# A change to a kernel

A Trainium2 kernel in raw Bass. Each change is traced through the code before it is run; then its result is given, and at the end why.

## The inputs

The reference program's inputs, by name, type and shape:

~~~text
x: float32 [8, 256, 128]
ctx_1024: float32 [8, 64, 128]
L0_attn_W_Q: float32 [16, 64, 128]
L0_attn_W_K: float32 [16, 64, 128]
L0_attn_W_V: float32 [16, 64, 128]
L0_attn_W_O: float32 [16, 128, 64]
L0_xattn_Wq: float32 [128, 128]
L0_xattn_bq: float32 [128]
L0_xattn_Wk: float32 [128, 128]
L0_xattn_bk: float32 [128]
L0_xattn_Wv: float32 [128, 128]
L0_xattn_bv: float32 [128]
L0_xattn_Wo: float32 [128, 128]
L0_xattn_bo: float32 [128]
L0_ffn_router_w: float32 [128, 14]
L0_ffn_rms_w: float32 [14, 128]
L0_ffn_w1: float32 [14, 128, 256]
L0_ffn_w2: float32 [14, 256, 128]
L0_ffn_rms_w_s: float32 [2, 128]
L0_ffn_w1_s: float32 [2, 128, 256]
L0_ffn_w2_s: float32 [2, 256, 128]
L1_attn_W_q: float32 [512, 128]
L1_attn_W_k: float32 [512, 128]
L1_attn_W_v: float32 [128, 128]
L1_attn_W_alpha_w: float32 [512, 128]
L1_attn_W_alpha_b: float32 [512]
L1_attn_W_o: float32 [128, 128]
L1_xattn_Wq: float32 [128, 128]
L1_ffn_router_w: float32 [64, 128]
L1_ffn_e_bias: float32 [64]
L1_ffn_Wg: float32 [64, 128, 64]
L1_ffn_Wu: float32 [64, 128, 64]
L1_ffn_Wd: float32 [64, 64, 128]
L1_ffn_SWg: float32 [128, 128]
L1_ffn_SWu: float32 [128, 128]
L1_ffn_SWd: float32 [128, 128]
~~~

## The kernel

This version passes the check below. Parts that the changes do not touch are left out, as marked.

~~~python
import math
from contextlib import ExitStack
import numpy as np
import concourse.bass as bass
from concourse import mybir
from concourse.alu_op_type import AluOpType as ALU
ACT = mybir.ActivationFunctionType
AX = mybir.AxisListType
F32 = mybir.dt.float32
F32R = mybir.dt.float32r
I32 = mybir.dt.int32
U32 = mybir.dt.uint32
F16 = mybir.dt.float16
ds = bass.ds
B, S, D = 8, 256, 128
N = B * S
T = N // 128
SC = 64
CH = 512
NC_ = N // CH
H0, DH = 16, 64
PAIRS = H0 // 2
# ... lines 23 to 33 left out
def decoder_program(nc, a, out):
# ... lines 35 to 38 left out
    ctx = ExitStack()
# ... lines 40 to 63 stand in the diff
        "coef_out": ("split_out1", B * SPLITS // 4 * 16),
# ... lines 65 to 76 left out
        "diag_done": ("q_done", 4),
# ... lines 78 to 83 stand in the diff
    }
    def sem(name):
        name = COUNTS_ON[name][0] if name in COUNTS_ON else name
        if name not in sems:
            sems[name] = ctx.enter_context(nc.semaphore(name))
        return sems[name]
    def on(name, n):
        return COUNTS_ON[name][1] + n
    def sb(name, shape, dt=F32, scope=ctx):
        return scope.enter_context(nc.sbuf_tensor(name, shape, dt))
    with ctx:
        PS = ctx.enter_context(nc.psum_tensor("PS", [128, 8 * CH], F32))
        def bank(n, w=CH, k=1):
            return PS[:, n * CH:n * CH + (k - 1) * CH + w]
        Xp = sb("Xp", [128, (B + 1) * S])
        X = Xp[:, S:].rearrange("p (t d) -> p t d", d=D)
# ... lines 100 to 155 left out
        R = H1 * S
        r0b = [keep[:, n * R:n * R + R] for n in range(2)]
# ... lines 158 to 169 stand in the diff
        Ul = sb("Ul", [128, CH], F32R, sa)
        mn = sb("mn", [128, 2, 4], F32, sa)
        ls = sb("ls", [128, 2, 4], F32, sa)
# ... lines 173 to 179 stand in the diff
        cv = sb("cv", [128, 4, 128], F32, cx)
# ... lines 181 to 184 left out
        wraw.close()
        WR = [sb(f"WR{k}", [128, 2 * HID], F32, sa) for k in range(2)]
        WS = [sb(f"WS{k}", [128, 4 * HID], F32R, sa) for k in range(2)]
        sa.close()
# ... lines 189 to 341 left out
        def scores(par, q):
            r, h = q // 2, q % 2
# ... lines 344 to 352 stand in the diff
            return slice(start, start + n) if isinstance(start, int) else ds(start, n)
# ... lines 354 to 357 left out
        STEPS = 2 * PAIRS
        def tiles(c):
            return range(4 * c, 4 * c + 4)
        def turn(n, c):
            return NC_ * n + c + (B - NC_ if n > 2 else 0)
        def ln_stats(dve, n, c, src=None):
# ... lines 364 to 369 left out
            if n == 1:
                dve.wait_ge(sem("ln_ag"), turn(n, c) + 1)
                dve.tensor_scalar(msx[:, tiles(c).start:tiles(c).stop], mv[:, tiles(c).start:tiles(c).stop, 1],
                                  1.0 + RMS_EPS, RMS_EPS * LN_EPS, ALU.mult, ALU.add)
            ln_shift(dve, turn(n, c), slice(4 * c, 4 * c + 4))
# ... lines 375 to 378 left out
        def ln_factors(pool, n, c):
            cc, k = slice(2 * c, 2 * c + 2) if n == 2 else slice(4 * c, 4 * c + 4), turn(n, c)
# ... lines 381 to 384 left out
        def ln_norm(act, n, c, src=None):
            act.wait_ge(sem("ln_factor"), 2 * turn(n, c) + 2)
# ... lines 387 to 396 left out
        def ln_hi(act, n, c):
            act.wait_ge(sem("ln_T"), turn(n, c) + 1)
            act.activation(XTh[:, c * CH:c * CH + CH], ln_bank(n, c), ACT.Copy).then_inc(sem("ln_hi"), 1)
        def ln_lo(dve, n, c):
            dve.wait_ge(sem("ln_hi"), turn(n, c) + 1)
            dve.tensor_tensor(XTl[:, c * CH:c * CH + CH], ln_bank(n, c), XTh[:, c * CH:c * CH + CH].bitcast(F32),
                              ALU.subtract).then_inc(sem("ln_lo"), 1)
# ... lines 404 to 411 left out
        def half(x, h):
            return x[:, h * HALF:h * HALF + HALF]
        def later(x, h):
            return half(x, h).rearrange("p (h t) -> p h t", t=S)[:, :, 1:]
# ... lines 416 to 425 left out
        def in_turn(first, second, behind):
            for c in range(NC_ + behind):
                if c < NC_:
                    first(c)
                if c >= behind:
# ... lines 431 to 445 stand in the diff
                              ("ebias", ebias), ("wsh", wsh)):
                sp.dma_start(dst[tuple([slice(None)] * len(dst.shape))], a[name]).then_inc(sem("l1_in"), 16)
            flat = lambda x, e: x[cols(e, 1), :, :].rearrange("o p n -> p (o n)")
# ... lines 449 to 454 left out
            def split_out(i, m):
                q, r = m // 3, m % 3
                if r < 2:
                    sp.dma_start(flat(w3s, i * 8 + 2 * q + r), WS[m % 2][:, 0:768].bitcast(F32)).then_inc(sem(f"split_out{m % 2}"), 16)
# ... lines 459 to 465 stand in the diff
                    raw_in(i, m)
# ... lines 467 to 501 left out
            def gates_in(j, s, half):
                for e in range(2):
                    cc = slice(half * 2 * CH, half * 2 * CH + 2 * CH)
                    sp.dma_start(GW[s][64 * e:64 * e + 64, cc],
                                 coef[cols(j * 2 + e, 1), cc].to_broadcast([64, 2 * CH])).then_inc(sem(f"gates_in{s}{half}"), 16)
# ... lines 507 to 520 left out
            def next_gates(j, s, more):
                for half in range(2):
                    sp.wait_ge(sem("fh_done"), j * 4 + 2 * half - 5)
# ... lines 524 to 537 left out
            for r in range(2):
                sp.wait_ge(sem("last_rows"), on("last_rows", 2 * r + 2))
                tt = slice(T - 4 + 2 * r, T - 2 + 2 * r)
# ... lines 541 to 543 left out
        def _(pool):
# ... lines 545 to 559 left out
            pool.affine_select(out=blockones[:, :], in_=blockones[:, :], compare_op=ALU.is_ge, fill=0.0,
# ... lines 561 to 568 stand in the diff
            pool.tensor_tensor(kn[:, :], kn[:, :], neghalf[:, 0:B], ALU.pow).then_inc(sem("ctx_pool"), 1)
            def divide(g, k):
                slot, par = (k - 1) % 4, (k - 1) % 2
                pool.wait_ge(sem("rl_done"), g + 1)
                for r, w in ((0, 128), (1, 256)):
                    v = P[:, slot, 256 * r:256 * r + 2 * w].rearrange("p (h c) -> p h c", h=2)
                    f = rl[:, par, 2 * r:2 * r + 2].rearrange("p (h o) -> p h o", o=1).to_broadcast([128, 2, w])
# ... lines 576 to 580 left out
            def split_rest(i, m, raw, w):
                pool.wait_ge(sem("w_rounded"), i * SPLITS + m + 1)
                pool.tensor_tensor(WS[m % 2][:, w:2 * w], raw, WS[m % 2][:, 0:w].bitcast(F32), ALU.subtract).then_inc(sem("split_done"), 1)
            def split_step(i, k):
# ... lines 585 to 592 left out
                elif r == 2:
                    pool.wait_ge(sem(f"split_out{m % 2}"), i * SPLITS // 2 * 16 + m // 2 * 16)
                    pool.tensor_tensor(WS[m % 2][:, 0:HID].bitcast(F32), WR[m % 2][:, 0:HID],
                                       rw[:, cols(i * 4 + q, 1)].to_broadcast([128, HID]), ALU.mult).then_inc(sem("w_rounded"), 1)
# ... lines 597 to 600 left out
            with pool.Fori(0, B // 2) as i:
                for k in range(STEPS):
# ... lines 603 to 626 left out
            for c in range(NC_):
                cc = slice(4 * c, 4 * c + 4)
                pool.wait_ge(sem("ln_mv"), turn(1, c) + 1)
# ... lines 630 to 708 left out
            halves = (slice(0, 8), slice(8, 16))
# ... lines 710 to 713 left out
            def shared_rest(c):
                pool.wait_ge(sem("sh_hh"), on("sh_hh", c + 1))
                if c >= 2:
                    pool.wait_ge(sem("sh_down"), on("sh_down", c - 1))
                pool.tensor_tensor(FHL[:, c % 2, :], FH[:, c % 2, :], FHH[:, c % 2, :].bitcast(F32), ALU.subtract).then_inc(sem("sh_hl"), 1)
# ... lines 719 to 726 left out
            for h, tt in enumerate(halves):
                pool.wait_ge(sem("f_step"), F_GROUPS + h)
# ... lines 729 to 735 stand in the diff
                early_product(k)
# ... lines 737 to 740 left out
            for h, tt in enumerate(halves):
                pool.wait_ge(sem("f_hi"), h + 1)
                pool.tensor_tensor(GI1[:, tt, 64:128], FM[:, tt, :], GI1[:, tt, 0:64].bitcast(F32), ALU.subtract).then_inc(sem("gates_split"), 1)
# ... lines 744 to 747 left out
        @block.scalar
# ... lines 749 to 769 stand in the diff
                src = bank(2 + b % 2)[:, b // 2 * 128:b // 2 * 128 + 128]
                act.activation(G2[:, b, :], src, ACT.Copy, scale=kn[:, b:b + 1]).then_inc(sem("ctx_act"), 1)
            def exps(g, k):
                par, slot = (k - 1) % 2, (k - 1) % 4
                for q in range(4):
                    c, w = piece(q)
                    act.wait_ge(sem("masked"), g * 4 + q + 1)
                    last = act.activation(P[:, slot, c:c + w], P[:, slot, c:c + w], ACT.Exp, scale=-1.0,
                                          bias=mn[:, par, q:q + 1], accum_out=ls[:, par, q:q + 1])
                last.then_inc(sem("exp_done"), 1)
            with act.Fori(0, B // 2) as i:
                for k in range(STEPS):
                    g = i * STEPS + k
# ... lines 783 to 791 stand in the diff
            in_turn(lambda c: ln_norm(act, 0, c), lambda c: ln_hi(act, 0, c), 1)
# ... lines 793 to 795 left out
            for c in range(NC_):
                act.wait_ge(sem("q_pe"), NC_ + c + 1)
                act.activation(RQ[:, c * CH:c * CH + CH], bank(c), ACT.Ln, scale=float(DX)).then_inc(sem("q_act"), 1)
            for c in range(NC_):
                act.wait_ge(sem("q_act"), NC_ + c + 1)
                act.activation(RQ[:, c * CH:c * CH + CH], RQ[:, c * CH:c * CH + CH], ACT.Exp, scale=-0.5).then_inc(sem("q_act"), 1)
            act.wait_ge(sem("ctx_pe"), CTX_PE["ke_ready"])
            act.activation(kTe[:, :], bank(0), ACT.Copy).then_inc(sem("ctx_act"), 1)
            act.wait_ge(sem("ctx_pe"), CTX_PE["ve_ready"])
            act.activation(vE[:, :, :], bank(1, CH, 2)[0:64, :].rearrange("p (b d) -> p b d", b=B), ACT.Copy).then_inc(sem("ctx_act"), 1)
            act.wait_ge(sem("ctx_pe"), CTX_PE["kk_ready"])
            act.activation(KK[:, :], bank(3), ACT.Copy, scale=1.0 / math.sqrt(D)).then_inc(sem("ctx_act"), 1)
            def scaled_rows(c):
                act.wait_ge(sem("rms"), 2 * c + 2)
                for t in tiles(c):
                    act.activation(XS[:, t, :], X[:, t, :], ACT.Identity, scale=rsx[:, t:t + 1], bias=nbx[:, t:t + 1]).then_inc(sem("xs_done"), 1)
            def scaled_T(c):
                act.wait_ge(sem("ln_T"), NC_ + c + 1)
                act.activation(XTs[:, c * CH:c * CH + CH], bank(c), ACT.Copy).then_inc(sem("ln_hi"), 1)
# ... lines 815 to 823 left out
            def shared_sum(c):
                act.wait_ge(sem("down_done"), 4 * c + 4 if c >= 2 else 8)
                act.activation(OT[:, c * CH:c * CH + CH], bank(c), ACT.Copy).then_inc(sem("sums_out"), 1)
            for n in range(8):
# ... lines 828 to 831 left out
                if n % 2 == 0:
                    act.wait_ge(sem("ln_factor"), 2 * turn(1, n // 2) + 2)
                if n == 4:
                    act.wait_ge(sem("xs_late"), 8)
                for t in (2 * n, 2 * n + 1):
                    act.activation(X[:, t, :], X[:, t, :], ACT.Identity, scale=rs[:, t:t + 1], bias=nb[:, t:t + 1]).then_inc(sem("ln_x"), 1)
            def slot_silu(j):
                act.wait_ge(sem("hs_ready"), on("hs_ready", j + 1))
                if j >= 2:
                    act.wait_ge(sem("ht_ready"), on("ht_ready", j - 1))
                act.activation(hS[j % 2][:, :], slot_h, ACT.Silu).then_inc(sem("hs_done"), 1)
            def slot_out(j):
                act.wait_ge(sem("yt_ready"), on("yt_ready", j + 1))
                if j >= RING:
                    act.wait_ge(sem(f"ys_out{j % RING}"), on(f"ys_out{j % RING}", j // RING * 16))
                act.activation(Y[j % RING][:, :], slot_y, ACT.Copy).then_inc(sem("yt_done"), 1)
# ... lines 848 to 861 left out
            def pair_norm(b):
                act.wait_ge(sem("ln_factor"), 2 * turn(2, b) + 2)
                for t in pair(b):
                    act.activation(X[:, t, :], part(sum2(b), t) if b else X[:, t, :], ACT.Identity, scale=rs[:, t:t + 1], bias=nb[:, t:t + 1]).then_inc(sem("ln_x"), 1)
            def pair_hi(b):
                act.wait_ge(sem("ln_T"), turn(2, b) + 1)
                act.activation(XTh[:, b * S:b * S + S], XT2, ACT.Copy).then_inc(sem("ln_hi"), 1)
            def query_and_decay(t):
# ... lines 870 to 878 left out
                act.activation(QS[:, p, :], QB, ACT.Copy, scale=1.0 / math.sqrt(64)).then_inc(sem("qs_done"), 1)
# ... lines 880 to 925 left out
            for g in range(B):
# ... lines 927 to 942 left out
                act.activation(half(dfb[g % 2], 1), state_input(1), ACT.Abs, scale=2.0).then_inc(sem("abs_done"), 1)
                if g == 0:
                    decay_in(1, bank(3))
            def rows_T(c):
                act.wait_ge(sem("ln_T"), turn(3, c) + 1)
                act.activation(XTf[:, c * CH:c * CH + CH], ln_bank(3, c), ACT.Copy).then_inc(sem("ln_hi"), 1)
# ... lines 949 to 958 left out
            for c in range(NC_):
                act.wait_ge(sem("e_pe"), c + 1)
                act.activation(PE_T[:, c * CH:c * CH + CH], bank(c)[0:64, :], ACT.Copy).then_inc(sem("e_act"), 1)
            in_turn(lambda c: ln_norm(act, 4, c), lambda c: ln_hi(act, 4, c), 1)
            for c in range(NC_):
                act.wait_ge(sem("router_T"), c + 1)
                act.activation(FL[:, c * CH:c * CH + CH], bank(4 + c)[0:64, :], ACT.Copy).then_inc(sem("router_out"), 1)
                if c % 2:
                    h = c // 2
                    act.wait_ge(sem("logits_T"), NC_ + h + 1)
                    act.activation(SCo[:, 8 * h:8 * h + 8, :], bank(4 + h).rearrange("p (t e) -> p t e", e=E1), ACT.Exp,
                                   scale=-1.0).then_inc(sem("f_exp"), 1)
            def early_out(k):
# ... lines 972 to 978 left out
                act.activation(UE[k], bank(5 if k < 14 else 6), ACT.Copy).then_inc(sem("ft_done"), 1)
            for c in range(NC_):
# ... lines 981 to 987 left out
                if c >= 2:
                    act.wait_ge(sem("sh_down"), on("sh_down", c - 1))
                act.activation(FHH[:, c % 2, :], FH[:, c % 2, :], ACT.Copy).then_inc(sem("sh_hh"), 1)
            for h in range(2):
                act.wait_ge(sem("f_step"), F_STEPS - 1 + h)
                act.activation(GI1[:, 8 * h:8 * h + 8, 0:64], FM[:, 8 * h:8 * h + 8, :], ACT.Copy).then_inc(sem("f_hi"), 1)
            for c in range(NC_):
                act.wait_ge(sem("gates_T"), c + 1)
                act.activation(SELT1[:, c * CH:c * CH + CH], bank(GATE_BANKS[c]), ACT.Copy).then_inc(sem("gates_out"), 1)
            def coef_out(c):
                act.wait_ge(sem("gates_T"), NC_ + c + 1)
                act.activation(FL[:, c * CH:c * CH + CH], bank(4 + c % 2 * 2)[0:64, :], ACT.Copy).then_inc(sem("coef_T"), 1)
            def round_f(U, k):
                act.wait_ge(sem("fh_done"), U + 1)
                act.activation(FHH[:, (k - 1) % 4, :], FH[:, (k - 1) % 4, :], ACT.Copy).then_inc(sem("fhh_done"), 1)
            act.wait_ge(sem("sh_down"), on("sh_down", NC_))
# ... lines 1004 to 1016 left out
            def final_sum(c):
                act.wait_ge(sem("fdown_done"), E1 * 2 + 7 + c)
                act.activation(OT1[:, c * CH:c * CH + CH], bank(c), ACT.Copy).then_inc(sem("sums_out"), 1)
# ... lines 1020 to 1027 left out
        def _(dve):
            dve.wait_ge(sem("consts"), 7)
            dve.memset(sel2[:, 64:72].bitcast(F32), 0.0)
            dve.tensor_tensor(sel2[:, 0:64], ident[:, 0:64], ident[:, 64:128], ALU.add).then_inc(sem("sel2_done"), 1)
            dve.tensor_reduce(halfones[:, :], ident[:, :].rearrange("p (a c) -> p a c", a=2), AX.X, ALU.add).then_inc(sem("halves"), 1)
# ... lines 1033 to 1042 stand in the diff
            dve.tensor_tensor(ck[:, :, :], by_head(0), bias(0, 4), ALU.add).then_inc(sem("ctx_dve"), 1)
            dve.wait_ge(sem("ctx_act"), CTX_ACT["ck_exp"])
            dve.tensor_scalar(ce[:, :, :], ce[:, :, :], 1.0, -1.0, ALU.min, ALU.add).then_inc(sem("ctx_dve"), 1)
            dve.wait_ge(sem("ctx_dve"), CTX_DVE["ck_neg"])
# ... lines 1047 to 1054 stand in the diff
            dve.tensor_tensor(GBT[:, :, :], bank(0, CH, 2).rearrange("p (b d) -> p b d", b=B),
                              blockones[:, :].rearrange("p (o d) -> p o d", o=1).to_broadcast([128, B, 128]),
                              ALU.mult).then_inc(sem("ctx_dve"), 1)
            def split_x(b, slot):
                dve.tensor_tensor(xl[slot][:, :], xall[:, ds(b * S, S)] if not isinstance(b, int) else xall[:, b * S:b * S + S],
                                  xh[slot][:, :].bitcast(F32), ALU.subtract).then_inc(sem("xl_done"), 1)
# ... lines 1061 to 1068 stand in the diff
            dve.wait_ge(sem("consts"), 7)
            dve.tensor_copy(wrh[:, 0:E0R], wr_in[:, :]).then_inc(sem("ctx_dve"), 1)
            dve.wait_ge(sem("ctx_dve"), CTX_DVE["wr_split"] - 1)
            dve.tensor_tensor(wrl[:, 0:E0R], wr_in[:, :], wrh[:, 0:E0R].bitcast(F32), ALU.subtract).then_inc(sem("ctx_dve"), 1)
            dve.wait_ge(sem("ctx_act"), CTX_ACT["g2_done"])
            dve.memset(bank(2, CH, 2), 0.0).then_inc(sem("s_ready"), 1)
            dve.wait_ge(sem("x_in"), 16)
            def mask_and_max(g, k):
                par, slot = (k - 1) % 2, (k - 1) % 4
                dve.wait_ge(sem("s_ready"), g + 1)
                dve.memset(scratch[:, 5:6], 0.0)
                for q in range(4):
                    c, w = piece(q)
                    dve.tensor_tensor_reduce(out=P[:, slot, c:c + w], in0=scores(par, q), in1=cmask[:, 256 - w:256],
                                             scale=1.0, scalar=3e38, op0=ALU.add, op1=ALU.min,
                                             accum_out=mn[:, par, q:q + 1]).then_inc(sem("masked"), 1)
            def invert(g, k):
                par = (k - 1) % 2
                dve.wait_ge(sem("exp_done"), g + 1)
                dve.reciprocal(rl[:, par, :], ls[:, par, :]).then_inc(sem("rl_done"), 1)
# ... lines 1089 to 1096 stand in the diff
                for k in range(STEPS):
                    g = i * STEPS + k
# ... lines 1099 to 1120 stand in the diff
                ln_lo(dve, 0, c)
            for c in range(NC_):
                cc = slice(c * CH, c * CH + CH)
# ... lines 1124 to 1139 left out
            dve.tensor_tensor(abr[32:33, :], abias[:, :], abr[0:1, :].bitcast(F32), ALU.subtract).then_inc(sem("l1_split"), 1)
            dve.tensor_tensor(wr1l[:, 0:E1], wr1_in[:, :], wr1h[:, 0:E1].bitcast(F32), ALU.subtract).then_inc(sem("l1_split"), 1)
            dve.tensor_tensor(wdl[:, :], wd_in[:, :], wdh[:, :].bitcast(F32), ALU.subtract).then_inc(sem("l1_split"), 1)
            dve.tensor_scalar(wo1e[:, :], wo1[:, :], EPS / 2, None, ALU.mult)
            dve.tensor_tensor(wshl[:, :], wsh[:, :], wshh[:, :].bitcast(F32), ALU.subtract).then_inc(sem("l1_split"), 1)
            for c in range(NC_):
                cc = slice(c * CH, c * CH + CH)
# ... lines 1147 to 1176 left out
            def choose(c):
# ... lines 1178 to 1191 left out
                dve.tensor_scalar(by_tile(chosen[:, :, cc]), RP[:, cc, 0:E0R], 2.9e38, None, ALU.is_ge).then_inc(sem("chosen_done"), 1)
# ... lines 1193 to 1309 left out
                    dve.wait_ge(sem("ht_ready"), on("ht_ready", i - 1))
                    if i >= 4:
                        dve.wait_ge(sem("yt_ready"), on("yt_ready", i - 3))
# ... lines 1313 to 1515 left out
            def last_norm():
                dve.wait_ge(sem("ln_factor"), 2 * turn(3, 3) + 2)
# ... lines 1518 to 1555 left out
            def shared_hidden(c):
                dve.wait_ge(sem("sh_u"), on("sh_u", c + 1))
# ... lines 1558 to 1600 left out
            def rest_f(U, k):
                dve.wait_ge(sem("fhh_done"), U + 1)
                dve.tensor_tensor(FHL[:, (k - 1) % 4, :], FH[:, (k - 1) % 4, :], FHH[:, (k - 1) % 4, :].bitcast(F32),
                                  ALU.subtract).then_inc(sem("fhl_done"), 1)
            dve.wait_ge(sem("sh_hl"), on("sh_hl", NC_))
            dve.wait_ge(sem("sh_hh"), on("sh_hh", NC_))
# ... lines 1607 to 1613 stand in the diff
            with dve.Fori(2, E1 // 4) as i:
# ... lines 1615 to 1628 left out
            dve.wait_ge(sem("ln_factor"), 2 * turn(5, NC_ - 1) + 2)
# ... lines 1630 to 1632 left out
        def _(pe):
            def mm3(dst, l, r, start=True, stop=True, skip=False):
                pe.matmul(dst, l[0], r[0], start=start, stop=False, skip_group_check=skip)
# ... lines 1636 to 1649 stand in the diff
                fold(n)
            pe.wait_ge(sem("ctx_in"), 64)
            pe.wait_ge(sem("consts"), 7)
            for n in range(2):
                for p in range(4):
# ... lines 1655 to 1662 stand in the diff
                last = pe.matmul(bank(2)[:, 2 * p:2 * p + 2], csq[:, p, :], halfones[:, :], start=True, stop=True)
# ... lines 1664 to 1666 left out
            for b in range(B):
                r = slice(b % 2 * 64, b % 2 * 64 + 64)
# ... lines 1669 to 1677 left out
            def project_u(g, k):
                b, p = k // PAIRS, k % PAIRS
                for h in range(2):
                    w = slice((2 * p + h) * 128, (2 * p + h) * 128 + 128)
                    last = mm3(UB[:, h * S:h * S + S], (Mh[:, w], Ml[:, w]), (xh[b][:, :], xl[b][:, :]))
                last.then_inc(sem("u_ready"), 1)
            def transposes(g, k):
                slot = (k - 2) % 4
                pe.wait_ge(sem("norm_done"), g + 1)
                pe.wait_ge(sem("pt_done"), g + 1)
                for h in range(2):
# ... lines 1689 to 1708 stand in the diff
                    g = i * STEPS + k
                    b = k // PAIRS
# ... lines 1711 to 1734 stand in the diff
                mm3(bank(4 + c), (wqh[:, :], wql[:, :]), (XTh[:, cc], XTl[:, cc])).then_inc(sem("q_pe"), 1)
# ... lines 1736 to 1748 left out
            for c in range(NC_):
                pe.wait_ge(sem("q_done"), c + 1)
                for t in tiles(c):
                    dst = bank(4 + c)[:, t % 4 * 128:t % 4 * 128 + 128]
                    last = pe.matmul(dst, Q[:, t * 128:t * 128 + 128], G2[:, t // 2, :], start=True, stop=True)
# ... lines 1754 to 1778 left out
            def shared_up(n):
# ... lines 1780 to 1782 left out
                else:
                    pe.wait_ge(sem("chosen_done"), on("chosen_done", n + 1))
                if n == 8:
                    pe.wait_ge(sem("xt_done"), on("xt_done", NT))
                    pe.wait_ge(sem("hs_done"), on("hs_done", NT))
                pe.matmul(bank(4 + m), WS0[:, e, m * 128:m * 128 + 128], XTs[:, c * CH:c * CH + CH],
                          start=True, stop=True).then_inc(sem("up_ready"), 1)
            def shared_out(n):
                c, e, m = n // 4, n // 2 % 2, n % 2
                pe.wait_ge(sem("sg_done"), n + 1)
                pe.matmul(bank(c), WS0[:, e, HID + m * 128:HID + m * 128 + 128], Hf[:, n % 4, :],
                          start=n % 4 == 0, stop=n % 4 == 3, skip_group_check=True).then_inc(sem("down_done"), 1)
# ... lines 1795 to 1799 left out
            def ranks():
                pe.wait_ge(sem("chosen_done"), on("chosen_done", NC_))
# ... lines 1802 to 1835 left out
                    pe.wait_ge(sem("hs_done"), on("hs_done", j))
                pe.matmul(slot_h, xTs[j % 2][:, :], W1E[:, ds(e, HID)], start=True, stop=True).then_inc(sem("hs_ready"), 1)
            def hidden_T(j):
                pe.wait_ge(sem("hs_done"), on("hs_done", j + 1))
# ... lines 1840 to 1842 left out
                pe.transpose(slot_hT[:, 128:256], hS[j % 2][:, 128:256], ident[:, :]).then_inc(sem("ht_ready"), 1)
# ... lines 1844 to 1849 left out
                last.then_inc(sem("yt_ready"), 1)
# ... lines 1851 to 2095 left out
                    start=False, skip=True).then_inc(sem("sh_down"), 1)
# ... lines 2097 to 2110 left out
            for c in range(NC_):
# ... lines 2112 to 2114 left out
                mm3(bank(6), (wshh[:, 0:128], wshl[:, 0:128]), (XTh[:, cc], XTl[:, cc])).then_inc(sem("sh_g"), 1)
                if c:
                    pe.wait_ge(sem("sh_h"), on("sh_h", c))
                mm3(bank(7), (wshh[:, 128:256], wshl[:, 128:256]), (XTh[:, cc], XTl[:, cc])).then_inc(sem("sh_u"), 1)
# ... lines 2119 to 2141 left out
            def gate_weights(k):
# ... lines 2143 to 2147 left out
                pe.matmul(bank(GATE_BANKS[k % 2]), fsel[s][:, :, :].rearrange("p e i -> p (e i)"), SELT1[:, c * CH:c * CH + CH],
                          start=True, stop=True).then_inc(sem("fgb_ready"), 1)
# ... lines 2150 to 2164 left out
            def expert_unit(i, k):
# ... lines 2166 to 2169 left out
                mm3(bank(4 + k % 2), *gate_product(k)).then_inc(sem("g_ready"), 1)
                pe.wait_ge(sem("fh_done"), U)
                mm3(bank(6 + k % 2), *up_product(k)).then_inc(sem("fu_ready"), 1)
# ... lines 2173 to 2192 left out
def host_layout(v):
    f = np.ascontiguousarray
    x, c = v["x"].reshape(N, D), v["ctx_1024"].reshape(B * SC, D)
    tiles = lambda m: m.reshape(-1, 128, m.shape[-1]).transpose(1, 0, 2)
    lay = lambda *m: np.stack(m, axis=1)
    rows = lambda m: m.reshape(2, 2, 4, DH, D).transpose(1, 3, 0, 2, 4).reshape(128, PAIRS, D)
    both = lambda n: np.concatenate([v["L0_ffn_" + n + "_s"], v["L0_ffn_" + n]])
# ... lines 2200 to 2206 stand in the diff
        "wr0": v["L0_ffn_router_w"], "rw": both("rms_w").T,
        "w12": np.concatenate([both("w1"), both("w2").reshape(E0, 2, 128, D).transpose(0, 2, 1, 3).reshape(E0, 128, HID)], axis=2),
# ... lines 2209 to 2213 left out
        "w3": np.concatenate([v["L1_ffn_" + n].reshape(E1 // 2, 2, D, I1).transpose(0, 2, 1, 3).reshape(E1 // 2, D, 128)
                              for n in ("Wg", "Wu")] + [v["L1_ffn_Wd"].reshape(E1 // 2, 128, D)], axis=2),
    }.items()}
def kernel(**inputs):
# ... lines 2218 to 2223 left out
    out = nc.dram_tensor("out", (128, T, D), F32, kind="ExternalOutput").ap()
    decoder_program(nc, drams, out)
    got = run_bass_kernel_spmd(nc, [{"in_" + k: m for k, m in arrays.items()}], core_ids=[0])
    return got.results[0]["out"].transpose(1, 0, 2).reshape(B, S, D)
~~~

## The check

Each version is built for the chip and then run in the instruction-level simulator with its race detector on. The run must end, and the outputs must be finite and agree with the reference within bounds. A version can fail by a data race, a semaphore race, a deadlock, NaN or inf, wrong values, a read of memory that it has not written, or a refusal by the build. The simulator fills memory that was never written with NaN and refuses most reads of bytes that still belong to an earlier tile.

## Change 1, to the kernel above

~~~diff
--- before.py
+++ after.py
@@ -40,24 +40,24 @@
     sems = {}
     COUNTS_ON = {
         "sh_g": ("u_ready", B * PAIRS),
-        "sh_u": ("vo_ready", B * PAIRS),
+        "sh_u": ("vo_ready", B * PAIRS // 2),
         "sh_sg": ("u_hi", B * PAIRS),
         "sh_h": ("u_lo", B * PAIRS),
         "sh_hh": ("exp_done", B * PAIRS + 1),
         "sh_hl": ("rl_done", B * PAIRS + 1),
-        "sh_down": ("pv_done", B * PAIRS + 3),
+        "sh_down": ("pv_done", B * PAIRS // 2 + 2),
         "xt_ready": ("t_ready", B * PAIRS + 2),
         "hs_ready": ("s_ready", B * PAIRS + 1),
-        "ht_ready": ("fold", 8),
+        "ht_ready": ("fold", 4),
         "xt_done": ("pt_done", B * PAIRS + 3),
         "ht_done": ("masked", 4 * (B * PAIRS + 1)),
-        "hs_done": ("vo_done", B * PAIRS + 1),
+        "hs_done": ("vo_done", B * PAIRS // 2 + 1),
         "yt_done": ("xh_done", B + 1),
         "hot_done": ("xl_done", B + 1),
-        "chosen_done": ("fold_lo", 8),
+        "chosen_done": ("fold_lo", 6),
         "route_consts": ("norm_done", B * PAIRS + 2),
         "route_init": ("split_done", B // 2 * SPLITS + 2),
-        "yt_ready": ("fold_hi", 8),
+        "yt_ready": ("fold_hi", 6),
         "xs_out": ("raw_in0", B * SPLITS // 4 * 16),
         "we_in": ("raw_in1", B * SPLITS // 4 * 16),
         "decay_out": ("split_out0", B * SPLITS // 4 * 16),
@@ -78,6 +78,8 @@
         "rank_ready": ("consts", 8),
         "last_rows": ("lg_exp", 1),
         "ys_out0": ("ctx_in", 64),
+        "fgb_ready": ("z_ready", B * PAIRS // 2 + 3),
+        "f_mask": ("z_out", B * PAIRS // 2 + 3),
         "ys_out1": ("w_vo_in", 32),
         "ys_out2": ("w_qk_in", 32),
         "ys_out3": ("l1_in", 16 * 7),
@@ -158,12 +160,15 @@
         sa = ExitStack()
         Mh = sb("Mh", [128, H0 * 128], F32R, sa)
         Ml = sb("Ml", [128, H0 * 128], F32R, sa)
-        NVh = sb("NVh", [128, H0 * 128], F32R, sa)
-        NVl = sb("NVl", [128, H0 * 128], F32R, sa)
+        wv = sb("wv", [128, H0 * DH], F32, sa)
+        wvh = sb("wvh", [128, H0 * DH], F32R, sa)
+        wvl = sb("wvl", [128, H0 * DH], F32R, sa)
+        wo = sb("wo", [128, PAIRS, 128], F32, sa)
         xall = sb("xall", [128, (B + 1) * S], F32, sa)
         xh = [sb(f"xh{k}", [128, S], F32R, sa) for k in range(2)]
         xl = [sb(f"xl{k}", [128, S], F32R, sa) for k in range(2)]
-        VO = sb("VO", [128, 2, H0, 128], F32, sa)
+        V = sb("V", [128, 2, H0 * DH], F32, sa)
+        ZT = sb("ZT", [128, 2, S], F32, sa)
         P = sb("P", [128, 4, 768], F32, sa)
         PT = sb("PT", [128, 2, 2, 384], F32, sa)
         Uh = sb("Uh", [128, CH], F32R, sa)
@@ -173,7 +178,7 @@
         rl = sb("rl", [128, 2, 4], F32, sa)
         rw = sb("rw", [128, E0], F32, sa)
         wraw = ExitStack()
-        w64 = {n: sb("w64" + n, [128, PAIRS, 128], F32, wraw) for n in "qkvo"}
+        w64 = {n: sb("w64" + n, [128, PAIRS, 128], F32, wraw) for n in "qk"}
         cx = ExitStack()
         ce = sb("ce", [128, 4, 128], F32, cx)
         ck = sb("ck", [128, 4, 128], F32, cx)
@@ -344,9 +349,9 @@
             c = (2 * par + r) * CH + h * (128 if r == 0 else 256)
             return PS[:, c:c + (128 if r == 0 else 256)]
         PTP = bank(4, CH, 2).rearrange("p (a c) -> p a c", a=2)[:, :, 0:384]
-        UB, OB = bank(6), bank(7)
+        UB, OB, ZB = bank(6), bank(7), bank(0)
         def fold_bank(n):
-            return bank(4 + n % 4)
+            return bank(4 + n)
         def bias(n, w):
             return brow[:, n * 128:n * 128 + 128].rearrange("p (o d) -> p o d", o=1).to_broadcast([128, w, 128])
         def cols(start, n):
@@ -431,15 +436,15 @@
                     second(c - behind)
         @block.sync
         def _(sp):
-            for n in "vo":
-                sp.dma_start(w64[n][:, :, :], a["w64" + n]).then_inc(sem("w_vo_in"), 16)
+            for n in "qk":
+                sp.dma_start(w64[n][:, :, :], a["w64" + n]).then_inc(sem("w_qk_in"), 16)
             sp.dma_start(ctxT[:, :], a["ctxT"]).then_inc(sem("ctx_in"), 16)
             sp.dma_start(wx[:, :, :], a["wx"]).then_inc(sem("ctx_in"), 16)
             sp.dma_start(brow[:, :], a["brow"]).then_inc(sem("ctx_in"), 16)
             sp.dma_start(bq[:, :], a["bq"]).then_inc(sem("ctx_in"), 16)
-            for n in "qk":
-                sp.dma_start(w64[n][:, :, :], a["w64" + n]).then_inc(sem("w_qk_in"), 16)
             sp.dma_start(xall[:, 0:N], a["xT"]).then_inc(sem("xT_in"), 16)
+            sp.dma_start(wv[:, :], a["wv"]).then_inc(sem("w_vo_in"), 16)
+            sp.dma_start(wo[:, :, :], a["wo"]).then_inc(sem("w_vo_in"), 16)
             sp.dma_start(X, a["x"]).then_inc(sem("x_in"), 16)
             sp.dma_start(wr_in[:, :], a["wr0"]).then_inc(sem("wr_in"), 16)
             for name, dst in (("wd", wd_in), ("abias", abias), ("wo1", wo1), ("wqe", wqe), ("wr1", wr1_in),
@@ -459,7 +464,7 @@
                 else:
                     sp.dma_start(flat(w12f, i * 4 + q), WS[m % 2][:, 0:2 * HID].bitcast(F32)).then_inc(sem(f"split_out{m % 2}"), 16)
             sp.dma_start(rw[:, :], a["rw"]).then_inc(sem("rw_in"), 16)
-            sp.wait_ge(sem("fold"), 8)
+            sp.wait_ge(sem("fold"), 4)
             with sp.Fori(0, B // 2) as i:
                 for m in range(SPLITS):
                     sp.wait_ge(sem("split_done"), i * SPLITS + m + 1)
@@ -561,8 +566,8 @@
                                base=DX - 1, pattern=[[DX, HX], [0, DX]], channel_multiplier=-1).then_inc(sem("consts"), 1)
             pool.memset(xall[:, N:], 0.0).then_inc(sem("consts"), 1)
             pool.memset(P[:, 2, :], 0.0).then_inc(sem("norm_done"), 1)
-            pool.memset(PT[:, 1, :, :], 0.0).then_inc(sem("pt_done"), 1)
-            pool.memset(VO[:, :, :, :], 0.0).then_inc(sem("vo_done"), 1)
+            pool.memset(PT[:, :, :, :], 0.0).then_inc(sem("pt_done"), 1)
+            pool.memset(V[:, :, :], 0.0).then_inc(sem("vo_done"), 1)
             pool.wait_ge(sem("ctx_dve"), CTX_DVE["ck_done"])
             pool.tensor_tensor(csq[:, :, :], ck[:, :, :], ck[:, :, :], ALU.mult).then_inc(sem("ctx_pool"), 1)
             pool.wait_ge(sem("ctx_dve"), CTX_DVE["kn_sum"])
@@ -729,7 +734,7 @@
                 g8 = lambda x: x[:, tt, :].rearrange("p t (g e) -> p (t g) e", e=8)
                 pool.tensor_tensor(g8(FM), g8(SF), gm[:, tt, :].rearrange("p t (g o) -> p (t g) o", o=1)
                                    .to_broadcast([128, 64, 8]), ALU.mult).then_inc(sem("f_mask"), 1)
-                pool.wait_ge(sem("f_mask"), h + 1)
+                pool.wait_ge(sem("f_mask"), on("f_mask", h + 1))
                 pool.tensor_tensor(FM[:, tt, :], FM[:, tt, :], zero[:, 0:1].rearrange("p (t o) -> p t o", o=1)
                                    .to_broadcast([128, 8, E1]), ALU.add).then_inc(sem("f_pool"), 1)
             for k in range(6, 10):
@@ -749,21 +754,23 @@
         def _(act):
             def fold_high(n):
                 act.wait_ge(sem("fold"), n + 1)
-                dst = (NVh if n < 4 else Mh)[:, n % 4 * CH:n % 4 * CH + CH]
-                act.activation(dst, fold_bank(n), ACT.Copy, scale=1.0 if n < 4 else -1.0 / math.sqrt(DH)).then_inc(sem("fold_hi"), 1)
+                act.activation(Mh[:, n * CH:n * CH + CH], fold_bank(n), ACT.Copy, scale=-1.0 / math.sqrt(DH)).then_inc(sem("fold_hi"), 1)
+            def value_high(n):
+                act.wait_ge(sem("w_vo_in"), 32)
+                act.activation(wvh[:, n * CH:n * CH + CH], wv[:, n * CH:n * CH + CH], ACT.Copy).then_inc(sem("fold_hi"), 1)
             for n in range(4):
                 fold_high(n)
             act.wait_ge(sem("ctx_dve"), CTX_DVE["ck_biased"])
             act.activation(ce[:, :, :], ck[:, :, :], ACT.Exp).then_inc(sem("ctx_act"), 1)
             act.activation(wqh[:, :], wx[:, 3, :], ACT.Copy).then_inc(sem("ctx_act"), 1)
-            for n in range(4, 8):
-                fold_high(n)
             def split_x(b, slot):
                 act.activation(xh[slot][:, :], xall[:, ds(b * S, S)] if not isinstance(b, int) else xall[:, b * S:b * S + S],
                                ACT.Copy).then_inc(sem("xh_done"), 1)
             act.wait_ge(sem("xT_in"), 16)
             act.wait_ge(sem("consts"), 8)
             split_x(0, 0)
+            for n in range(2):
+                value_high(n)
             act.wait_ge(sem("ctx_pool"), CTX_POOL["kn_done"])
             act.wait_ge(sem("ctx_pe"), CTX_PE["g2_ready"])
             for b in range(B):
@@ -783,9 +790,10 @@
                     act.wait_ge(sem("u_ready"), g + 1)
                     act.activation(Uh[:, :], UB, ACT.Copy).then_inc(sem("u_hi"), 1)
                     exps(g, k)
-                    act.wait_ge(sem("vo_ready"), g + 1)
-                    t, q4 = k % 2, k % 8 // 2
-                    act.activation(VO[:, t, 4 * q4:4 * q4 + 4, :], UB, ACT.Copy).then_inc(sem("vo_done"), 1)
+                    if k % 2:
+                        t, half_ = k // 2 % 2, k // 4 % 2
+                        act.wait_ge(sem("vo_ready"), i * (STEPS // 2) + k // 2 + 1)
+                        act.activation(V[:, t, half_ * CH:half_ * CH + CH], UB, ACT.Copy).then_inc(sem("vo_done"), 1)
                     if k in (4, 12):
                         split_x(i * 2 + (1 if k == 4 else 2), 1 if k == 4 else 0)
             exps(B * PAIRS, 0)
@@ -1033,10 +1041,13 @@
             by_head = lambda n: bank(n).rearrange("p (a d) -> p a d", a=4)
             def fold_rest(n):
                 dve.wait_ge(sem("fold_hi"), n + 1)
-                cols = slice(n % 4 * CH, n % 4 * CH + CH)
-                hi, lo = (NVh, NVl) if n < 4 else (Mh, Ml)
-                dve.scalar_tensor_tensor(lo[:, cols], fold_bank(n), 1.0 if n < 4 else -1.0 / math.sqrt(DH),
-                                         hi[:, cols].bitcast(F32), ALU.mult, ALU.subtract).then_inc(sem("fold_lo"), 1)
+                cols = slice(n * CH, n * CH + CH)
+                dve.scalar_tensor_tensor(Ml[:, cols], fold_bank(n), -1.0 / math.sqrt(DH),
+                                         Mh[:, cols].bitcast(F32), ALU.mult, ALU.subtract).then_inc(sem("fold_lo"), 1)
+            def value_low(n):
+                cols = slice(n * CH, n * CH + CH)
+                dve.wait_ge(sem("fold_hi"), 4 + n + 1)
+                dve.tensor_tensor(wvl[:, cols], wv[:, cols], wvh[:, cols].bitcast(F32), ALU.subtract).then_inc(sem("fold_lo"), 1)
             for n in range(4):
                 fold_rest(n)
             dve.wait_ge(sem("ctx_pe"), CTX_PE["ck_ready"])
@@ -1047,8 +1058,6 @@
             dve.tensor_tensor(ck[:, :, :], ck[:, :, :], ce[:, :, :], ALU.max).then_inc(sem("ctx_dve"), 1)
             dve.wait_ge(sem("ctx_pe"), CTX_PE["cv_ready"])
             dve.tensor_tensor(cv[:, :, :], by_head(1), bias(1, 4), ALU.add).then_inc(sem("ctx_dve"), 1)
-            for n in range(4, 8):
-                fold_rest(n)
             dve.wait_ge(sem("ctx_pe"), CTX_PE["kn_ready"])
             dve.tensor_scalar(kn[:, :], bank(2, B), float(S), None, ALU.mult).then_inc(sem("ctx_dve"), 1)
             dve.wait_ge(sem("ctx_pe"), CTX_PE["gt_ready"])
@@ -1061,8 +1070,10 @@
             dve.wait_ge(sem("xh_done"), 1)
             split_x(0, 0)
             dve.memset(Xp[:, 0:S], 0.0)
-            dve.wait_ge(sem("fold_lo"), 8)
+            dve.wait_ge(sem("fold_lo"), 4)
             dve.memset(bank(7), 0.0).then_inc(sem("acc_free"), 1)
+            for n in range(2):
+                value_low(n)
             dve.wait_ge(sem("ctx_act"), CTX_ACT["wq_hi"])
             dve.tensor_tensor(wql[:, :], wx[:, 3, :], wqh[:, :].bitcast(F32), ALU.subtract).then_inc(sem("ctx_dve"), 1)
             dve.wait_ge(sem("wr_in"), 16)
@@ -1089,8 +1100,11 @@
             def copy_pt(g, k):
                 dve.wait_ge(sem("t_ready"), g + 1)
                 dve.tensor_copy(PT[:, k % 2, :, :], PTP).then_inc(sem("pt_done"), 1)
-            def add_out(b, g):
-                dve.wait_ge(sem("pv_done"), g + 1)
+            def copy_z(n, units=slice(0, 2)):
+                dve.wait_ge(sem("z_ready"), n)
+                dve.tensor_copy(ZT[:, units, :], ZB.rearrange("p (u s) -> p u s", u=2)[:, units, :]).then_inc(sem("z_out"), 1)
+            def add_out(b, n):
+                dve.wait_ge(sem("pv_done"), n)
                 x = Xp[:, ds(b * S, S)] if not isinstance(b, int) else Xp[:, b * S:b * S + S]
                 dve.tensor_tensor(x, x, OB[:, 0:256], ALU.add).then_inc(sem("acc_free"), 1)
             with dve.Fori(0, B // 2) as i:
@@ -1099,22 +1113,32 @@
                     mask_and_max(g, k)
                     dve.wait_ge(sem("u_hi"), g + 1)
                     dve.tensor_tensor(Ul[:, :], UB, Uh[:, :].bitcast(F32), ALU.subtract).then_inc(sem("u_lo"), 1)
-                    copy_pt(g, k)
-                    if k in (2, 10):
-                        add_out(i * 2 + k // 8, g)
-                    invert(g, k)
+                    if k % 2:
+                        copy_pt(g, k)
+                        if k in (3, 11):
+                            add_out(i * 2 + k // 8, i * (STEPS // 2) + k // 2 + 1)
+                        invert(g, k)
+                    else:
+                        copy_z(i * (STEPS // 2) + k // 2 + 1)
+                        invert(g, k)
+                        copy_pt(g, k)
                     if k in (4, 12):
                         dve.wait_ge(sem("xh_done"), i * 2 + (2 if k == 4 else 3))
                         split_x(i * 2 + (1 if k == 4 else 2), 1 if k == 4 else 0)
             G = B * PAIRS
             mask_and_max(G, 0)
+            copy_z(G // 2 + 1)
             copy_pt(G, 0)
             invert(G, 0)
-            copy_pt(G + 1, 1)
+            copy_z(G // 2 + 2, slice(0, 1))
             for c in range(3):
+                if c == 1:
+                    copy_pt(G + 1, 1)
+                if c == 2:
+                    copy_z(G // 2 + 3, slice(1, 2))
                 dve.wait_ge(sem("acc_free"), 2 * c + 4)
                 ln_stats(dve, 0, c)
-            add_out(B, G + 2)
+            add_out(B, G // 2 + 2)
             dve.wait_ge(sem("acc_free"), B + 2)
             ln_stats(dve, 0, 3)
             for c in range(NC_):
@@ -1607,7 +1631,7 @@
             dve.wait_ge(sem("sh_down"), on("sh_down", NC_))
             for k in range(16):
                 dve.wait_ge(sem("f_early"), k + 1)
-                dve.wait_ge(sem("fgb_ready"), k + 1)
+                dve.wait_ge(sem("fgb_ready"), on("fgb_ready", k + 1))
                 dve.tensor_tensor(FH[:, k % 4, :], SG[k], bank(GATE_BANKS[k % 2]), ALU.mult).then_inc(sem("fh_done"), 1)
                 if k:
                     rest_f(k, k)
@@ -1636,14 +1660,11 @@
                 pe.matmul(dst, l[0], r[1], start=False, stop=False, skip_group_check=skip)
                 return pe.matmul(dst, l[1], r[0], start=False, stop=stop, skip_group_check=skip)
             def fold(n):
-                pe.wait_ge(sem("w_vo_in" if n < 4 else "w_qk_in"), 32)
-                if n >= 4:
-                    pe.wait_ge(sem("fold_lo"), n - 2)
-                l, r = (w64["v"], w64["o"]) if n < 4 else (w64["q"], w64["k"])
+                pe.wait_ge(sem("w_qk_in"), 32)
                 for h in range(4):
                     for m in range(2):
-                        rows, p = slice(m * 64, m * 64 + 64), n % 4 // 2 * 4 + h
-                        last = pe.matmul(fold_bank(n + m)[:, h * 128:h * 128 + 128], l[rows, p, :], r[rows, p, :], start=True, stop=True)
+                        rows, p = slice(m * 64, m * 64 + 64), n // 2 * 4 + h
+                        last = pe.matmul(fold_bank(n + m)[:, h * 128:h * 128 + 128], w64["q"][rows, p, :], w64["k"][rows, p, :], start=True, stop=True)
                         if h == 3:
                             last.then_inc(sem("fold"), 1)
             for n in (0, 2):
@@ -1655,8 +1676,6 @@
                     dst = bank(n)[:, p * 128:p * 128 + 128]
                     last = pe.matmul(dst, ctxT[:, p * 128:p * 128 + 128], wx[:, n, :], start=True, stop=True)
                 last.then_inc(sem("ctx_pe"), 1)
-            for n in (4, 6):
-                fold(n)
             pe.wait_ge(sem("halves"), 1)
             pe.wait_ge(sem("ctx_pool"), CTX_POOL["ck_sq"])
             for p in range(4):
@@ -1689,20 +1708,30 @@
                     for j, c in enumerate((h * 128, 256 + h * 256, 384 + h * 256)):
                         last = pe.transpose(bank(4 + h)[:, j * 128:j * 128 + 128], P[:, slot, c:c + 128], ident[:, :])
                 last.then_inc(sem("t_ready"), 1)
-            def weighted_sums(g, k, turn=None):
-                p, par = (k - 3) % PAIRS, (k - 3) % 2
+            def head_values(g, k, units=(0, 1)):
                 pe.wait_ge(sem("pt_done"), g + 1)
-                if p == 0:
+                for blk in range(2):
+                    for u in units:
+                        p = (k - 4 + u) % PAIRS
+                        for h in range(2):
+                            dst = ZB[h * DH:h * DH + DH, u * S + blk * 128:u * S + S]
+                            col = (2 * p + h) * DH
+                            last = pe.matmul(dst, V[:, blk, col:col + DH], PT[:, u, h, 256 * blk:256 + 128 * blk],
+                                             start=blk == 0 and u == 0, stop=blk == 1, skip_group_check=True)
+                last.then_inc(sem("z_ready"), 1)
+            def heads_out(n, k, turn=None):
+                pe.wait_ge(sem("z_out"), n)
+                first = (k - 5) % PAIRS
+                if first == 0:
                     pe.wait_ge(sem("acc_free"), turn * 2 + k // PAIRS + 2)
-                for h in range(2):
-                    for dst, blk, half in ((0, 0, 0), (128, 1, 0), (128, 2, 1)):
-                        first = p == 0 and h == 0 and dst == 0
-                        last = pe.matmul(OB[:, dst:dst + 128], PT[:, par, h, blk * 128:blk * 128 + 128],
-                                         VO[:, half, 2 * p + h, :], start=first, stop=(p == PAIRS - 1 and h == 1),
-                                         skip_group_check=True)
+                for u in range(2):
+                    for r in range(2):
+                        last = pe.matmul(OB[:, r * 128:r * 128 + 128], ZT[:, u, r * 128:r * 128 + 128], wo[:, first + u, :],
+                                         start=first + u + r == 0, stop=first + u == PAIRS - 1, skip_group_check=True)
                 last.then_inc(sem("pv_done"), 1)
-            pe.wait_ge(sem("fold_lo"), 8)
+            pe.wait_ge(sem("fold_lo"), 6)
             pe.wait_ge(sem("consts"), 7)
+            pe.wait_ge(sem("w_vo_in"), 32)
             pe.wait_ge(sem("acc_free"), 1)
             with pe.Fori(0, B // 2) as i:
                 for k in range(STEPS):
@@ -1711,24 +1740,35 @@
                     if k % PAIRS == 0:
                         pe.wait_ge(sem("xl_done"), i * 2 + b + 1)
                         pe.wait_ge(sem("xh_done"), i * 2 + b + 1)
-                    pe.wait_ge(sem("vo_done"), g + 1)
+                    if k % 2 == 0:
+                        pe.wait_ge(sem("vo_done"), i * (STEPS // 2) + k // 2 + 1)
                     project_u(g, k)
-                    transposes(g, k)
-                    weighted_sums(g, k, i)
-                    pe.wait_ge(sem("u_lo"), g + 1)
-                    t, q4 = k % 2, k % 8 // 2
-                    mm3(UB, (xh[b][:, t * 128:t * 128 + 128], xl[b][:, t * 128:t * 128 + 128]),
-                        (NVh[:, q4 * CH:q4 * CH + CH], NVl[:, q4 * CH:q4 * CH + CH])).then_inc(sem("vo_ready"), 1)
+                    if k % 2:
+                        heads_out(i * (STEPS // 2) + k // 2 + 1, k, i)
+                        transposes(g, k)
+                        pe.wait_ge(sem("u_lo"), g + 1)
+                        t, half_ = k // 2 % 2, k // 4 % 2
+                        mm3(UB, (xh[b][:, t * 128:t * 128 + 128], xl[b][:, t * 128:t * 128 + 128]),
+                            (wvh[:, half_ * CH:half_ * CH + CH], wvl[:, half_ * CH:half_ * CH + CH])).then_inc(sem("vo_ready"), 1)
+                    else:
+                        head_values(g, k)
+                        transposes(g, k)
+                        pe.wait_ge(sem("u_lo"), g + 1)
                     par = k % 2
+                    mm3(bank(2 * par + 1), (xh[b][:, 128:256], xl[b][:, 128:256]), (Uh[:, :], Ul[:, :]))
+                    if par == 0:
+                        pe.wait_ge(sem("z_out"), i * (STEPS // 2) + k // 2 + 1)
                     mm3(bank(2 * par, 256), (xh[b][:, 0:128], xl[b][:, 0:128]),
                         (Uh[:, :].rearrange("p (h c) -> p h c", h=2)[:, :, 0:128],
-                         Ul[:, :].rearrange("p (h c) -> p h c", h=2)[:, :, 0:128]))
-                    mm3(bank(2 * par + 1), (xh[b][:, 128:256], xl[b][:, 128:256]),
-                        (Uh[:, :], Ul[:, :])).then_inc(sem("s_ready"), 1)
-            for k in range(3):
-                if k < 2:
-                    transposes(B * PAIRS + k, k)
-                weighted_sums(B * PAIRS + k, k)
+                         Ul[:, :].rearrange("p (h c) -> p h c", h=2)[:, :, 0:128])).then_inc(sem("s_ready"), 1)
+            G = B * PAIRS
+            head_values(G, 0)
+            transposes(G, 0)
+            heads_out(G // 2 + 1, 1)
+            head_values(G + 1, 2, (0,))
+            transposes(G + 1, 1)
+            head_values(G + 2, 2, (1,))
+            heads_out(G // 2 + 3, 3)
             def project_query(c):
                 cc = slice(c * CH, c * CH + CH)
                 pe.wait_ge(sem("ln_lo"), c + 1)
@@ -2200,7 +2240,8 @@
     return {k: f(m) for k, m in {
         "x": tiles(x), "xT": x.T, "ctxT": c.T,
         "w64q": rows(v["L0_attn_W_Q"]), "w64k": rows(v["L0_attn_W_K"]),
-        "w64v": rows(v["L0_attn_W_V"]), "w64o": rows(v["L0_attn_W_O"].transpose(0, 2, 1)),
+        "wv": v["L0_attn_W_V"].reshape(H0 * DH, D).T,
+        "wo": v["L0_attn_W_O"].transpose(0, 2, 1).reshape(PAIRS, 2 * DH, D).transpose(1, 0, 2),
         "wx": lay(*(v["L0_xattn_W" + n].T for n in "kvoq")),
         "brow": np.broadcast_to(np.concatenate([v["L0_xattn_b" + n] for n in "kvo"])[None], (128, 3 * 128)),
         "bq": v["L0_xattn_bq"][:, None],
~~~

### Trace

1. Hunks in order.
- COUNTS_ON: new bases for `sh_u`, `sh_down`, `ht_ready`, `hs_done`, `chosen_done`, `yt_ready`; `fgb_ready` moves onto `z_ready` and `f_mask` onto `z_out`.
- Buffers: NVh, NVl and VO go; wv, wvh, wvl, wo, V and ZT come. `w64` keeps only q and k.
- `ZB = bank(0)`; fold banks 4..7.
- SP: DMA order changes, and the `fold` wait is 4.
- Pool: memsets all of PT and of V.
- ACT: `value_high`; V copied on odd k only.
- DVE: `value_low`, `copy_z`, new order in the loop and tail.
- PE: `head_values` on even k, `heads_out` on odd k, new tail. Host: `wv`, `wo`.

2. Totals against bases.
- `fold`: two calls by two increments = 4. `fold_hi` and `fold_lo`: 4+2 = 6.
- `vo_ready`: 8 odd steps by 4 trips = 32; `vo_done` = 33 with the memset.
- `pv_done`: 32 + 2 tail calls = 34 = `B * PAIRS // 2 + 2`.
- `z_ready`: 32 + 3 = 35; `z_out`: 32 + 3 = 35.
- `pt_done`: 1+64+2 = 67, unchanged. All agree. The printed waits on `fgb_ready` and `f_mask` go through `on`; other waits on them could only be in omitted lines.

3. Setup. Could the first `head_values` hit bank 0 while GBT reads it? PE waits `acc_free` 1, and DVE issues that memset after the GBT instruction that reads bank 0. Bank 7's memset follows `fold_lo` 4; each fold_rest follows ACT's `fold_hi`, so both readers are finished. wv reaches `value_low` through ACT's `w_vo_in` 32 and `fold_hi` 5, 6. wo is covered by PE's own `w_vo_in` 32.

4. Step g=0. `head_values` needs pt_done 1 and vo_done 1, which are the whole-buffer memsets. It yields zeros. At k=1 `heads_out` has first=4 and start=False on bank 7: adding zero to zero, or overwriting with zero. At k=2, p=6,7 reads the still-zero half 1 of V. The sum lands in `Xp[:, 0:S]`, memset to 0.

5. UB (bank 6). Odd k: the earlier contents are U of k-1, and PE waited `u_lo` in that step; Ul itself follows `u_hi`. Even k: V's product was there. vo_done >= i*8+k//2+1: for i=0, k=2 this is 2, memset plus the copy at k=1. For i=3, k=14 it is 32 = 1+31. UB is free each time.

6. V reuse. Half 0 is filled at k=1,3 and read at k=4,6 (p=0..3), then refilled at 9,11. Half 1 is filled at 5,7, read at 8,10, refilled at 13,15 and read at the next trip's 0,2. ACT's refill waits on `vo_ready`, from a PE matmul behind those reads; the Trainium skill's TensorE page says matmuls complete in program order. V reuse is ordered.

7. Bank 0 shared with scores. Even step k: scores of k-2 were read by mask at k-1. `pt_done` >= g+1 includes copy_pt(g-1), which stands behind that mask on DVE. Scores then return to bank 0 only after `z_out` >= i*8+k//2+1, this step's copy_z. Bank 1 is written earlier, but its reader is the same mask at k-1. DVE's mask at even k reads banks 2,3, so no two engines meet in bank 0. `s_ready` now sits on the bank 0 product, the last issued, so it covers both.

8. Start flags in ZB. The Trainium skill's PSUM page says a starting matmul clears the bank's bits for the quadrants written. blk=0,u=0,h=0 clears quadrants 0,1; h=1 clears 2,3. u=1 then overwrites columns 256..511; blk=1 accumulates at 128..255 and 384..511. The output at partition 64 with 64 columns is a valid column-tile start. Widths: `PT[..., 0:256]` to 256 columns, `256:384` to 128. The PT layout is keys0/queries0, keys0/queries1, keys1/queries1, which matches.

9. OB. k=5: first=0, start only at u=r=0; r=1 finds clear bits and overwrites, and u=1 adds. acc_free >= 2 is add_out at k=3; k=13 needs 3 from k=11. add_out waits i*8+2 at k=3 and i*8+6 at k=11, the matching heads_out counts. Batch index: k=3 adds to b=2i, i.e. batch 2i-1, whose pairs 6,7 have just been added.

10. PT and ZT. copy_pt(g) waits for transposes, issued behind head_values(g). copy_z(k+2) waits on z_ready from behind heads_out(k+1). Neither overwrites data in use.

11. Even steps put invert before copy_pt. Does that expose `rl[:, par]` to divide(g-2)? copy_pt(g-1) waited for transposes(g-1), which waited norm_done >= g, i.e. divide(g-2) finished. For a cycle: copy_z needs head_values, which needs copy_pt(g-1) and, through `vo_done`, ACT's V copy of step g-1; transposes(g) needs divide(g-1), which needs invert(g-1), already issued. No cycle.

12. Tail, G=64. head_values(64,0): pt_done 65, pairs 60,61. copy_z(33) gives z_out 33; heads_out has first=4. head_values(65,2,(0,)): pt_done 66, p=6, starting. head_values(66,2,(1,)): pt_done 67, p=7, start=False, but columns 256..511 were cleared by the u=0 start, so they overwrite. Is DVE still reading bank 0 in copy_z(34)? pt_done 67 comes from copy_pt(G+1) at c==1, behind copy_z(34). heads_out waits 35, produced at c==2. add_out waits 34, met. The acc_free waits 4,6,8 are below 9, and B+2=10 follows add_out.

13. Overlay. WR takes 4 KiB and WS 8 KiB, 12 KiB in all, over w64, which is now 8 KiB. If `cx` is closed before WR is allocated, WS[1] falls on ce and ck. The printed writers of WS are split helpers; the Pool loop's order is left out. Normal use of WS[1] comes after split m=0, and Pool's divide(0) implies DVE has passed the context work. SP's raw loads go only to WR, over w64q, guarded by fold 4.

14. Later overlays of `sa`. wv+wvh+wvl+wo = 16 KiB, equal to NVh+NVl, so xall keeps its place; V+ZT is 10 KiB against 16, moving P and PT down 6 KiB. wo is live in the tail where NVl was not. What is placed there later is left out and cannot be charged. Total space shrinks.

15. Host. wv is [D, 1024], columns head*64+dh; wo rows are h*64+dh for each pair. Both match V's columns and ZT's partitions.

16. Weighing. No printed line fails. The riskiest new access is head_values in bank 0 beside the scores, closed by `pt_done` and by PE's `z_out` wait before the bank 0 scores. The remaining doubt is the unseen overlays. A pass is expected.

Verdict before the run: it passes the check (chance of passing: 70 in 100).

### Result

The version failed with a data race.

~~~text
RaceCondition: Single-core race (core 0)
READ(V) without proper synchronization with prior op WRITE(V) which is Activation instruction #377, but this READ is only synchronized with Activation instructions through #372.
Prior Instruction I-1942 : ACT Activation wait:S[vo_ready]>=R[Activation_tmp_1939] out=[dt.float32@V_set+1536:[[2048, 128], [1, 512]]] in=[dt.float32@PS_set+3072:[[4096, 128], [1, 512]], 0, 1, 0] func=ActivationFunctionType.Copy  update:S[vo_done]++1
Current Instruction I-5707 :  PE Matmult out=[dt.float32@PS_set+128:[[4096, 64], [1, 128]]] in=[dt.float32@PT_set+256:[[1536, 128], [1, 128]], dt.float32@V_set+1536:[[2048, 128], [1, 64]]] start_tensor_calc=False stop_tensor_calc=True tile_size=(128, 64) tile_position=(0, 0) 
~~~

## Trying a fix

The message sets a read of V by PE (I-5707) against the write by ACT (I-1942, `Activation` instruction #377); PE is synchronized only through #372. V+1536 is `V[:, 1, 512:1024]`, which ACT writes at k=7 and k=15. The matmul reads it with output PS+128 and PT+256, so blk=1, u=0, h=0, p=4: `head_values` at k=0 or 8. In the loop, `vo_done` is awaited outside the function. The tail calls the new `head_values(G, 0)` without it. The last loop wait, k=14 of trip 3, asks for 32; the copy at k=15 makes 33. PE's `u_lo` 64 covers only the `Uh` copy, #372; four exps and the V copy follow. `pt_done` 65 never follows that copy either. The repair needs `vo_done` 33 before the first tail read, which then covers all three tail calls.

~~~diff
--- before.py
+++ after.py
@@ -1763,4 +1763,5 @@
                          Ul[:, :].rearrange("p (h c) -> p h c", h=2)[:, :, 0:128])).then_inc(sem("s_ready"), 1)
             G = B * PAIRS
+            pe.wait_ge(sem("vo_done"), G // 2 + 1)
             head_values(G, 0)
             transposes(G, 0)
~~~

The memset and 32 odd-step copies give exactly 33 increments, so the wait counts ACT's last V copy and can be met: that copy needs `vo_ready` 32, issued by PE before the tail. Later increments under `hs_done` start above 33 and come much later. No buffer grows. The remaining risk is a second fault hidden behind this one, in the left-out overlays of `sa` or in left-out waits on moved counts; that keeps the chance moderate. Chance of passing: 77 in 100.

The patched version passed the check.

The run confirms that the missing order was the tail's: with `vo_done` 33 awaited, no second fault showed. It says nothing of a chip, where the patched version was not run. The wait cures the fault without surplus order, since the first tail call already reads `V[:, 1, 512:640]`, filled by the last copy. No buffer, pairing or reordering of the change is given up. One wait placed ahead of `head_values(G, 0)` serves the later two calls.

## Why change 1 failed

The Trainium skill's overview states the rule: engines run in parallel and synchronise only through semaphores, so a read has to stand behind a wait that follows the write it needs, either on the producer's own count or through a chain of other waits. Before the change, PE waited for `vo_done` on every step, and the tail reads that needed the final `VO` copy stood behind `transposes(B * PAIRS + 1, 1)`. A chip could multiply with the previous batch's V and give wrong sums.

The trace in hindsight. Step 12 went wrong. It tested the tail's `head_values` calls against `pt_done`, bank 0 and the start flags, but never asked who orders V. The statement in step 16 that no printed line fails is false for the same reason: the tail's `head_values(G, 0)` is printed and has no sufficient wait before it. Step 6 proved only that refills do not overtake reads. For the opposite direction it wrote that half 1 is "refilled at 13,15 and read at the next trip's 0,2", where a wait at the top of that trip covers the copies. The last trip has no next one.

The numbers stood on the page: step 2 gives a total of 33, and step 5 gives the last wait as 32 = 1+31, used there only for UB.

In the kernel before the change, the tail's first `weighted_sums` has p=5, heads 10 and 11, written at k=12 and 13 and covered by the last loop wait. The later ones come behind a `norm_done` wait of 66, which reaches back through `exp_done` 65 to `exps(B * PAIRS, 0)`, after the last VO copy. The new tail reads p=4 and 5 across both blocks at once, ahead of that chain. The patched version puts the order there directly.

To carry over. When a pipelined loop's consumer is re-spaced and drained in a tail, take for each tail read the producer's count at the write it needs, and compare it with the highest value of that semaphore that the consumer's engine has waited for by then. If that value is too low, the read needs another chain of waits that follows the write, as `norm_done` 66 gave before the change, or a wait of its own. A wait at the top of the next trip protects nothing after the last trip.
